# A change to a kernel

A Trainium2 kernel in raw Bass. Each change is traced through the code before it is run; then its result is given, and at the end why.

## The inputs

From the reference program:

~~~python
kernel_name = 'mk_flamingo_gated_d2_seqx_r8_fbb3c4'
~~~

The reference program's inputs, by name, type and shape:

~~~text
x: float32 [16, 128, 256]
ctx_2048: float32 [16, 128, 256]
g_xattn: float32 [2]
g_ffn: float32 [2]
L0_ffn_W_syn: float32 [1024, 256]
L0_ffn_b_syn: float32 [1024]
L0_ffn_W_out: float32 [256, 1024]
L0_ffn_b_out: float32 [256]
L0_ffn_gamma: float32 [256]
L0_ffn_beta: float32 [256]
L1_xattn_ssm_kernel: float32 [16, 256]
L1_xattn_D: float32 [16]
L1_ffn_gate_w: float32 [64, 256]
L1_ffn_w_gate_up: float32 [64, 352, 256]
L1_ffn_w_down: float32 [64, 256, 176]
L1_ffn_ws_gate_up: float32 [704, 256]
L1_ffn_ws_down: float32 [256, 352]
~~~

## The kernel

This version passes the check below. Parts that the changes do not touch are left out, as marked.

~~~python
import concourse.bass as bass
from concourse import mybir
from contextlib import ExitStack
def build(nc, x, ctxn, ctxT, ctxH, toep, gates_in, wsynT, woutT, bsyn, bout, gamma, beta, ssm_D,
          gateT, wexp, wd1, wsgu, wsd, out):
    f32, bf16, i32, u32 = mybir.dt.float32, mybir.dt.bfloat16, mybir.dt.int32, mybir.dt.uint32
    ALU = mybir.AluOpType
    ACT = mybir.ActivationFunctionType
    AX = mybir.AxisListType
    P = 128
    NT = 16
    D = 256
    N = 1024
# ... lines 14 to 20 left out
    FAR = 60.0
    BIG = 2.0 ** 64
    SIG = 13.3
    DENS = N * 0.1755
    NTD = 8
    T = NT * P
    E = 64
    K = 6
    F = 176
    F1 = F - P
    GU = 368
    CAP = 256
    ROW = 272
    CT, CE, CW = D, D + 1, D + 1 + K
    FS = [(0, P), (P, P), (2 * P, 96)]
    FSH = 352
    MAXB = 96
    NPAIR = NT // 2
    WS = 8
    ODD = 64
    TAKEN = -3e38
    PARTS = (128, 128, 112, 112, 96, 96, 96, 96)
    STEPS = ((16, 32.0), (32, 32.0))
# ... lines 44 to 50 stand in the diff
    acc_heads = [a_[0:T, :].rearrange("(b h j) d -> h b j d", h=NH, j=HD) for a_ in acc]
    acc_lines = [a_[0:T, :].rearrange("(p r) d -> p r d", r=NT) for a_ in acc]
    out_lines = out.rearrange("b l d -> (b l) d").rearrange("(p r) d -> p r d", r=NT)
    with ExitStack() as ctx:
        def sb(name, shape, dt=f32):
            return ctx.enter_context(nc.sbuf_tensor(name, shape, dt))
        def sem(name):
            return ctx.enter_context(nc.semaphore(name))
        X = sb("X", [P, NT, D])
        Z = sb("Z", [P, NT * N])
        z = Z[:, :].rearrange("p (t n) -> p t n", n=N)
        prods = Z[:, 9920:9920 + 2048]
        kv = Z[:, 7168:7168 + 4 * NT * NCOL].rearrange("p (a m b r) -> p a m b r", a=2, m=2, b=NT)
        kv_st = Z[:, 12256:12256 + 6 * NT * NCOL].rearrange("p (a m b r) -> p a m b r", a=3, m=2, b=NT)
        qx = Z[:, 0:2 * NT * NH * WIDE].rearrange("p (l b h w) -> p l b h w", l=2, b=NT, h=NH)
        H2 = sb("H2", [P, NT, D])
        qT = sb("qT", [P, 2, NT, P])
        wt = sb("wt", [P, 4, N])
        wsyn = wt[:, 0:2, :]
        wout = wt[:, 2:4, :].rearrange("p a n -> p (a n)").rearrange("p (c d) -> p c d", c=8)
        hh = sb("hh", [P, 4, N])
        hidden, hidT = hh[:, 0:2, :], hh[:, 2:4, :]
        attn = hidT[:, 0, :].rearrange("p (a e d) -> p a e d", a=2, e=2)
        qn = hidT[:, 1, 0:512].rearrange("p (a d) -> p a d", a=2)
        vTs = hidT[:, 1, 512:1024].rearrange("p (a e s) -> p a e s", a=2, e=2)
        ctx_s = sb("ctx_s", [P, 2, D])
# ... lines 77 to 80 left out
        hs = sb("hs", [P, 2, D])
        hTs = sb("hTs", [P, 2, 2, P])
        bsyn_b = sb("bsyn_b", [P, N])
        bout_b = sb("bout_b", [P, D])
        gam_b = sb("gam_b", [P, D])
        bet_b = sb("bet_b", [P, D])
# ... lines 87 to 105 left out
        wcut = sb("wcut", [P, 2])
        wneg = sb("wneg", [P, 2])
        spread = sb("spread", [P, 2])
        thr = sb("thr", [P, NT])
        cnt = sb("cnt", [P, NT])
        cnt_1 = sb("cnt_1", [P, NT])
        cnt_2 = sb("cnt_2", [P, NT])
        thr_2 = sb("thr_2", [P, NT])
        step_2 = sb("step_2", [P, 2])
        lo = sb("lo", [P, NT]); clo = sb("clo", [P, NT])
        hi = sb("hi", [P, NT]); chi = sb("chi", [P, NT])
        up = sb("up", [P, NT], u32); dn = sb("dn", [P, NT], u32)
        t1 = sb("t1", [P, NT]); t2 = sb("t2", [P, NT]); t3 = sb("t3", [P, NT])
        m8 = sb("m8", [P, 2, 8])
        hib = sb("hib", [P, NT]); below = sb("below", [P, NT])
        m9 = sb("m9", [P, NT, 9])
        m9s = sb("m9s", [P, NT, 9])
        bad = sb("bad", [P, 1])
        bad_i = sb("bad_i", [P, 1], i32)
        H = Z[:, 12032:12032 + NT * ROW].rearrange("p (t d) -> p t d", t=NT)
        back = [b.rearrange("p (t d) -> p t d", t=NT) for b in (qT[:, :, :, :].rearrange("p l b i -> p (l b i)"), Z[:, 0:NT * D])]
        H2f = H2[:, :, :].rearrange("p t d -> p (t d)")
        shid = H2f[:, 0:1536].rearrange("p (a c t) -> p a c t", a=2, c=3)
# ... lines 129 to 134 stand in the diff
        xTs = qTf.rearrange("p (u k t) -> p u k t", u=NPAIR, k=2)
        xT = xTs[:, 0:2]
        base = xTs.rearrange("p u k t -> p u (k t)")
        wtf = wt[:, :, :].rearrange("p a n -> p (a n)")
        wsgu_sb = wtf[:, 0:2 * 2 * FSH].rearrange("p (k f) -> p k f", k=2)
        wgu_sb = w_sb[:, :, 0:2 * GU].rearrange("p a (k f) -> p a k f", k=2)
        wd0_sb = w_sb[:, :, 2 * GU:2 * GU + D]
        wd1_sb = wtf[:, 1408:1408 + WS * D].rearrange("p (a d) -> p a d", a=WS)
        hidf = hidden[:, :, :].rearrange("p a n -> p (a n)")
        hid0 = hidf[:, 0:512].rearrange("p (a t) -> p a t", a=2)
        hid1 = hidf[:, 512:1024].rearrange("p (a t) -> p a t", a=2)
        hidTf = hidT[:, :, :].rearrange("p a n -> p (a n)")
        kv_sq = qTf[:, 0:4 * NT * NCOL].rearrange("p (a m b r) -> p a m b r", a=2, m=2, b=NT)
        kvb = sb("kvb", [P, 2, 2 * NT * NCOL])
        co_1 = sb("co_1", [P, 2 * NT * NCOL])
        co = [wtf[:, 0:2 * NT * NCOL], co_1[:, :]]
        kvbf = kvb[:, :, :].rearrange("p a n -> p (a n)")
        wraw = [Z[:, 0:2 * N].rearrange("p (a n) -> p a n", a=2), kvbf[:, 0:2 * N].rearrange("p (a n) -> p a n", a=2)]
        quarters = [hidTf[:, 0:1024], hidTf[:, 1024:2048], kvbf[:, 0:1024], kvbf[:, 1024:2048]]
        y_sb = hidTf.rearrange("p (a b d) -> p a b d", a=4, b=2)
        fill = sb("fill", [P, 2, ROW])
        wsd_sb = sb("wsd_sb", [P, 3, D])
        gate_sb = sb("gate_sb", [P, 2, E])
# ... lines 158 to 165 left out
        order_f = tables[:, 5 * E:6 * E]
# ... lines 167 to 181 left out
        e6 = sb("e6", [P, 2, 2, K])
# ... lines 183 to 188 left out
        slot = sb("slot", [P, NT, K], i32)
        wsel = sb("wsel", [P, 4, 2, K])
        wtok = sb("wtok", [P, 8, 2])
        toki = sb("toki", [P, 8, 2], i32)
# ... lines 193 to 275 left out
        filled = sem("filled")
# ... lines 277 to 295 left out
        guA_done = sem("guA_done")
        guC_done = sem("guC_done")
        silA_done = sem("silA_done")
        silC_done = sem("silC_done")
        y_done = sem("y_done")
        y_ready = sem("y_ready")
        tok_ready = sem("tok_ready")
        ov_vals = sem("ov_vals")
        ov_sums = sem("ov_sums")
        ov_ready = sem("ov_ready")
        padded = sem("padded")
        gcol_ready = sem("gcol_ready")
        o_w = [sem("o_w0"), sem("o_w1")]
        o_col = sem("o_col")
        o_tok = sem("o_tok")
        o_x = [sem("o_x0"), sem("o_x1")]
        o_free = sem("o_free")
        o_T = sem("o_T")
        o_Tr = sem("o_Tr")
        o_gu = sem("o_gu")
        o_silu = sem("o_silu")
        o_hid = sem("o_hid")
        o_y = sem("o_y")
# ... lines 319 to 327 stand in the diff
        head_in = [sem("head_in0"), sem("head_in1")]
        tick = {n: sem("tick_" + n) for n in ("pool", "dve", "sp", "pe", "act")}
        def alone(eng, name):
            eng.sem_inc(tick[name], 1)
        def there(t):
            return type(t) is not int or 0 <= t < NT
        def later(t):
            return type(t) is not int or t >= 2
        EARLY, LATE = 6, NT - 2
        def pipeline(eng, first, last, body):
            for b in range(first, EARLY):
                body(b, b % 2)
            with eng.Fori(EARLY // 2, LATE // 2) as i:
                body(2 * i, 0)
                body(2 * i + 1, 1)
            for b in range(LATE, last + 1):
                body(b, b % 2)
        block = ctx.enter_context(nc.Block())
        def bc(ap, n):
            return ap.rearrange("(a n) -> a n", a=1).to_broadcast([P, n])
        @block.sync
        def _(sp):
            def load_x(c):
# ... lines 351 to 392 left out
                else:
                    sp.wait_ge(kvq_out[h % 2], 16 * ((h - EARLY_HEADS) // 2) + 16)
                sp.dma_start(dst, kv_rows[h]).then_inc(done, 16)
            def load_early(i):
                load_toep(2 * i, i % 2)
                load_products(2 * i, kvb[:, i % 2], kv_in[i % 2])
            def load_even(i):
                sp.wait_ge(co_out[i % 2], 16 * (i // 2) + 16)
                sp.dma_start(kv[:, 0].rearrange("p m b r -> p (m b r)"), co_rows[i]).then_inc(kv_in[0], 16)
            def load_odd(i):
                load_toep(2 * i + 1, i % 2)
                load_products(2 * i + 1, kv[:, 1].rearrange("p m b r -> p (m b r)"), kv_in[1])
            sp.wait_ge(w_ready, 2)
            load_early(0)
            load_early(1)
            sp.dma_start(gate_sb[:, :, :], gateT).then_inc(gate_in, 16)
            sp.dma_start(wsd_sb[:, 0:2, :], wsd[0:2 * P, :].rearrange("(c p) d -> p c d", p=P)).then_inc(ws_in, 16)
            sp.dma_start(wsd_sb[0:96, 2, :], wsd[2 * P:FSH, :]).then_inc(ws_in, 16)
            for i in range(NPAIR):
                if i + 2 < NPAIR:
                    sp.wait_ge(conv_done, i + 1)
                    load_early(i + 2)
                sp.wait_ge(co_ready, i + 1)
# ... lines 416 to 422 stand in the diff
            for b in range(NT):
                for e in range(5 * b, min(5 * b + 5, E)):
                    sp.dma_start(rows_v[e, 0:CAP, :].rearrange("(p b) d -> p (b d)", b=2),
                                 fill[:, :, :].rearrange("p b d -> p (b d)")).then_inc(filled, 16)
                sp.wait_ge(var4_ready, b + 1)
                sp.dma_start(x_rows.rearrange("(h b j) d -> b h j d", b=NT, j=HD)[b], X[:, b, :]).then_inc(rows_out, 16)
                if b == NT // 2 - 1:
                    sp.wait_ge(hid_ready, 10)
                    load_even(0)
                    load_odd(0)
            def seed_rows(u):
                sp.wait_ge(x3_done, u + 1)
                for t in range(2 * u, 2 * u + 2):
                    sp.dma_start(acc_heads[0][t], X[:, t, :]).then_inc(seeded, 16)
            def seed_base(w):
                sp.wait_ge(base_ready, w + 1)
                for q in range(2):
                    sp.dma_start(acc_heads[1][2 * w + q], base[:, w, q * D:(q + 1) * D]).then_inc(seeded, 16)
            def load_xh(g):
                sp.dma_start(X[:, 4 * g:4 * g + 4, :],
                             x_rows[4 * g * P:4 * (g + 1) * P, :].rearrange("(t p) d -> p t d", p=P)).then_inc(x_in[g], 16)
            sp.wait_ge(hs_ready, 2 * NT)
            sp.wait_ge(rows_out, 16 * NT)
# ... lines 446 to 464 left out
            def expert_at(r):
                alone(sp, "sp")
                return sp.value_load(order_i[0:1, bass.ds(r, 1)], min_val=0, max_val=E - 1)
            def load_rows(r, s, p):
                sp.dma_start(xs_sb[0:p, s].rearrange("p b d -> p (b d)"),
# ... lines 470 to 478 left out
                load_weights(expert_at(s), s, w_in[s])
            seed_base(NPAIR - 1)
            sp.wait_ge(scattered, 16 * NT * K)
            for s in range(4):
                load_rows(s, s, PARTS[0])
            for s in range(4, WS):
                load_weights(expert_at(s), s, w_in[s])
            def next_rows(r, s, p):
                sp.wait_ge(tok_ready, r - 3)
                sp.wait_ge(xT_full, r - 3)
                load_rows(r, s, p)
            def refill(i, near, far):
                for g in range(0, WS, 2):
                    for j in range(2):
                        next_rows(WS * i + 6 + g + j, (g + 2 + j) % 4, near if g < 2 else far)
                    for j in range(2):
                        sp.wait_ge(y_done, WS * i + g + j + 1)
                        load_weights(expert_at(WS * i + WS + g + j), g + j, w_in[g + j])
            for r in range(4, 6):
                next_rows(r, r % 4, PARTS[0])
            for lo_, hi_ in ((0, 1), (1, 2), (2, 3), (3, 4), (4, 7)):
                with sp.Fori(lo_, hi_) as i:
# ... lines 501 to 506 stand in the diff
            n = sp.value_load(nov_i[0:1, 0:1], min_val=1, max_val=MAXB // 2)
            sp.wait_ge(padded, 32 * n)
            alone(sp, "sp")
            with sp.Fori(0, n) as b:
                for j in range(2):
                    e = sp.value_load(eb_i[0:1, 0, bass.ds(2 * b + j, 1)], min_val=0, max_val=E - 1)
                    row = sp.value_load(eb_i[0:1, 1, bass.ds(2 * b + j, 1)], min_val=0, max_val=E * T)
                    if j == 0:
                        sp.wait_ge(o_yr, 2 * b + 1)
# ... lines 516 to 524 stand in the diff
            alone(sp, "sp")
            for c in range(4):
                sp.dma_start(back[0][:, 4 * c:4 * c + 4, :], acc_lines[0][:, 4 * c:4 * c + 4, :]).then_inc(back_in[c], 16)
            for c in range(4):
                sp.wait_ge(sum_done, c + 1)
                sp.dma_start(out_lines[:, 4 * c:4 * c + 4, :], back[0][:, 4 * c:4 * c + 4, :]).then_inc(rows_out, 16)
            sp.wait_ge(rows_out, 16 * (NT + 4))
        @block.gpsimd
        def _(pool):
            pool.memset(ident[:, :], 0.0)
            pool.memset(onesf[:, :], 1.0)
            pool.memset(eps2[:, 0:1], 0.0)
            pool.memset(eps2[:, 1:2], 1e-5)
            pool.iota(pid[:, :], pattern=[[0, 1]], base=0, channel_multiplier=1, allow_small_or_imprecise_dtypes=True)
            pool.memset(neghalf[:, :], -0.5).then_inc(p_step, 1)
            pool.wait_ge(p_step, 1)
            pool.affine_select(out=ident[:, :], in_=ident[:, :], compare_op=ALU.not_equal, fill=1.0,
                               base=0, pattern=[[-1, P]], channel_multiplier=1)
            pool.iota(iota9[:, :], pattern=[[1, 9]], base=0, channel_multiplier=0,
                      allow_small_or_imprecise_dtypes=True).then_inc(consts, 1)
            def pow_input(c):
                pool.wait_ge(var_ready, c + 1)
                pool.tensor_tensor(rstd[:, 4 * c:4 * c + 4], mv[:, 4 * c:4 * c + 4, 1], neghalf[:, 0:4], ALU.pow).then_inc(rstd_ready, 1)
# ... lines 548 to 552 left out
            pool.memset(fill[:, :, :], 0.0).then_inc(p_step, 1)
            pool.wait_ge(p_step, 2)
            pool.affine_select(out=tri[:, :], in_=tri[:, :], compare_op=ALU.is_gt, fill=0.0,
                               base=0, pattern=[[1, P]], channel_multiplier=-1)
            pool.affine_select(out=trii[:, :], in_=trii[:, :], compare_op=ALU.is_ge, fill=0.0,
                               base=0, pattern=[[1, E]], channel_multiplier=-1)
            for t_, base, pat, cm in ((iota_e, 0, [[1, E]], 0), (iota_row, 1, [[T, E]], 0),
                                      (dump, E * T, [[0, 1]], 1)):
                pool.iota(t_[:, :], pattern=pat, base=base, channel_multiplier=cm, allow_small_or_imprecise_dtypes=True)
            pow_input(0)
            def pow_tile(t, ready, done):
                pool.wait_ge(ready, t + 1)
                alone(pool, "pool")
                pool.tensor_tensor(rstd[:, bass.ds(t, 1)], mv[:, t, 1:2], neghalf[:, 0:1], ALU.pow).then_inc(done, 1)
# ... lines 567 to 598 left out
            pool.iota(fill[:, :, CT:CT + 1], pattern=[[P, 2], [0, 1]], base=T, channel_multiplier=1,
# ... lines 600 to 604 left out
                    pool.wait_ge(conv_done, i - 1)
                pool.tensor_scalar(tdiag[:, par, :], ident[:, :], D_b[:, h:h + 1], None, ALU.mult).then_inc(tdiag_ready, 1)
                pool.wait_ge(head_in[par], 16 * (i // 2) + 16)
                pool.wait_ge(tdiag_ready, 2 * i + 1)
                pool.tensor_tensor(tdiag[:, par, :], tdiag[:, par, :], toep_s[:, par, 0, :], ALU.add).then_inc(tdiag_ready, 1)
            def norms(b, par):
                if there(b):
                    pow_tile(b, var3_ready, rstd3_ready)
                if there(b - 1):
                    pow_tile(b - 1, var4_ready, rstd4_ready)
                    pool.wait_ge(rstd4_ready, 3 * b - 2)
                    alone(pool, "pool")
                    pool.tensor_tensor(shift[:, bass.ds(b - 1, 1)], mv[:, b - 1, 0:1], rstd[:, bass.ds(b - 1, 1)], ALU.mult).then_inc(rstd4_ready, 1)
                    pool.wait_ge(rstd4_ready, 3 * b - 1)
                    alone(pool, "pool")
                    pool.tensor_tensor(shift[:, bass.ds(b - 1, 1)], eps2[:, 0:1], shift[:, bass.ds(b - 1, 1)], ALU.subtract).then_inc(rstd4_ready, 1)
            pipeline(pool, 0, NT, norms)
            pool.wait_ge(hid_ready, NT)
            pool.iota(H[:, :, CT:CT + 1], pattern=[[HD, NT], [0, 1]], base=0, channel_multiplier=1,
                      allow_small_or_imprecise_dtypes=True).then_inc(c_done, 1)
            pool.wait_ge(c_done, 2)
            pool.tensor_scalar(H[:, :, CT], H[:, :, CT], row_f[:, 0:1], None, ALU.add)
            pool.memset(H[:, :, CW + K:ROW], 0.0).then_inc(c_done, 1)
# ... lines 628 to 634 stand in the diff
            def scatter(t, k):
                pool.indirect_dma_start(
                    out=xs_rows[:, :],
                    out_offset=bass.IndirectOffsetOnAxis(ap=slot[:, t, k:k + 1], axis=0),
                    in_=H[:, t, :], in_offset=None).then_inc(scattered, 16)
            pow_pair(0)
            for u in range(NPAIR):
                pool.wait_ge(slots_ready, u + 1)
                for k in range(K - 1):
                    scatter(2 * u, k)
                if u + 1 < NPAIR:
                    pow_pair(u + 1)
                scatter(2 * u, K - 1)
                for k in range(K):
                    scatter(2 * u + 1, k)
            pool.wait_ge(ov_ready, 2)
            pool.wait_ge(scattered, 16 * NT * K)
            n = pool.value_load(nov_i[0:1, 0:1], min_val=1, max_val=MAXB // 2)
            with pool.Fori(0, n) as b:
                pool.tensor_copy(gcol[:, :], gidx[:, bass.ds(2 * b, 2)]).then_inc(gcol_ready, 1)
                pool.wait_ge(gcol_ready, b + 1)
                alone(pool, "pool")
                for j in range(2):
                    pool.indirect_dma_start(out=xs_rows[:, :], out_offset=bass.IndirectOffsetOnAxis(ap=gcol[:, j:j + 1], axis=0),
                                            in_=fill[:, j, :], in_offset=None).then_inc(padded, 16)
# ... lines 660 to 683 stand in the diff
                    alone(pool, "pool")
                    pool.indirect_dma_start(
                        out=acc[0][:, :], out_offset=bass.IndirectOffsetOnAxis(ap=toki[:, j, 0:1], axis=0),
                        in_=y_sb[:, j, 0, :], in_offset=None, compute_op=ALU.add).then_inc(o_add, 16)
                    pool.wait_ge(o_add, 32 * b + 16 * j + 16)
                    alone(pool, "pool")
                pool.sem_inc(o_free, 1)
        @block.tensor
        def _(pe):
            pe.wait_ge(consts, 1)
            def scores(b, par):
                pe.wait_ge(ctx_in[par], 16 * (b - par) + 32)
                pe.wait_ge(qn_ready, b + 1)
                if later(b):
                    pe.wait_ge(attn_ready, b - 1)
                for e in range(2):
                    m = pe.matmul(psum[:, par, e * D:(e + 1) * D], ctx_s[:, par, e * P:(e + 1) * P], qn[:, par, :],
                                  start=True, stop=True)
                m.then_inc(sc_done, 1)
            def mix(b, par):
                pe.wait_ge(attn_ready, b + 1)
                pe.wait_ge(v_scaled, b + 1)
                if later(b + 1):
                    pe.wait_ge(x1_done, b)
                for e in range(2):
                    m = pe.matmul(psum[:, 2, 0:D], vTs[:, par, e, :], attn[:, par, e, :], start=(e == 0), stop=(e == 1))
                m.then_inc(pv_done, 1)
            def turn(b, par):
# ... lines 712 to 726 left out
            def first_blocks(b, par):
# ... lines 728 to 742 left out
                if there(b - 2):
                    turn(b - 2, par)
            pipeline(pe, -1, NT + 2, first_blocks)
            def conv(par, first, src):
                w = 8 * NCOL
                for g in range(2):
                    r = [src[:, (16 * m_ + 8 * g) * NCOL:(16 * m_ + 8 * g + 8) * NCOL] for m_ in range(2)]
                    pe.matmul(psum[:, first + g, 0:w], tdiag[:, par, :], r[0], start=True, stop=True)
                    pe.matmul(psum[:, first + 2 + g, 0:w], toep_s[:, par, 1, :], r[0], start=True, stop=False)
                    m = pe.matmul(psum[:, first + 2 + g, 0:w], tdiag[:, par, :], r[1], start=False, stop=True)
# ... lines 753 to 785 left out
            def project(b, par):
# ... lines 787 to 789 left out
                for c in range(8):
                    m = pe.matmul(psum[:, par, 0:D], hidT[:, par, c * P:(c + 1) * P], wout[:, c, :], start=(c == 0), stop=(c == 7))
# ... lines 792 to 807 left out
            def x3_turn(n):
# ... lines 809 to 813 left out
                for q in range(2):
                    pe.matmul(x3p[:, q * D:(q + 1) * D], ident[:, :], X[:, 2 * n + q, :],
                              start=(q == 0), stop=False, skip_group_check=True)
                pe.wait_ge(o3_ready, 2 * n + 2)
                for q in range(2):
                    for l in range(2):
                        r = quarters[(2 * n + q) % 4].rearrange("p (s l t) -> p s l t", s=4, l=2)
                        for s_ in range(4):
                            m = pe.matmul(x3p[:, q * D + l * P:q * D + (l + 1) * P], r[:, s_, l], ident[:, :],
# ... lines 823 to 864 left out
            def shared_down(w):
# ... lines 866 to 868 left out
                for j in range(2):
                    for c, (f0, fw) in enumerate(FS):
                        m = pe.matmul(s_y[:, j * D:(j + 1) * D], shid[0:fw, par, c, j * P:(j + 1) * P],
# ... lines 872 to 913 left out
            def transposes(i, g, p, first):
                e, s, par = WS * i + g, g % 4, g % 2
                pe.wait_ge(xs_in[s], 16 * (2 * i + g // 4) + 16)
                if not first:
                    pe.wait_ge(xT_ready, e - 1)
                for j in range(2):
                    for k in range(2):
                        m = pe.transpose(pT[par][:, (2 * k + j) * p:(2 * k + j + 1) * p],
                                         xs_sb[0:p, s, j, k * P:(k + 1) * P], ident[0:p, 0:p])
                m.then_inc(xT_full, 1)
            def up(i, s, p, first):
# ... lines 925 to 927 left out
                if not first:
# ... lines 929 to 938 left out
            def down_pair(i, s, p):
                pe.wait_ge(xhid_ready, WS * i + s + 2)
                for q in range(2):
                    for j in range(2):
                        pe.matmul(pY[q][0:p, j * D:(j + 1) * D], hid0[:, q, j * p:(j + 1) * p],
                                  wd0_sb[:, s + q, :], start=(j == 0), stop=False, skip_group_check=True)
                for j in range(2):
                    for q in range(2):
                        r = slice(ODD * q, ODD * q + F1)
                        m = pe.matmul(pY[q][0:p, j * D:(j + 1) * D], hid1[r, q, j * p:(j + 1) * p],
# ... lines 949 to 951 left out
            def pair(i, g, p, before):
                h, a, o = i - (g == 0), (g - 2) % WS, p if g else before
# ... lines 954 to 959 left out
            p0 = PARTS[0]
# ... lines 961 to 970 left out
            for lo_, hi_ in PHASES:
                with pe.Fori(lo_, hi_) as i:
                    for g in range(0, WS, 2):
                        pair(i, g, PARTS[lo_], PARTS[lo_ - 1])
            up(E // WS - 1, WS - 1, PARTS[-1], False)
            down_pair(E // WS - 1, WS - 2, PARTS[-1])
            n = pe.value_load(nov_i[0:1, 0:1], min_val=1, max_val=MAXB // 2)
            with pe.Fori(0, n) as b:
                for j in range(2):
                    pe.wait_ge(o_x[j], 16 * b + 16)
                    for k in range(2):
                        m = pe.transpose(pT[j][:, k * P:(k + 1) * P], xs_sb[:, j, 0, k * P:(k + 1) * P], ident[:, :])
# ... lines 983 to 994 left out
                for j in range(2):
                    pe.wait_ge(o_hid, 2 * b + j + 1)
                    pe.matmul(pY[j][:, 0:D], hid0[:, j, 0:P], wd0_sb[:, j, :], start=True, stop=False)
                    r = slice(ODD * j, ODD * j + F1)
                    pe.matmul(pY[j][:, 0:D], hid1[r, j, 0:P], wd1_sb[r, j, :], start=False, stop=True).then_inc(o_y, 1)
        @block.scalar
        def _(act):
            act.dma_start(gates[:, :], bc(gates_in, 4)).then_inc(gates_on, 16)
            for dst, src, n in ((gam_b, gamma, D), (bet_b, beta, D), (bout_b, bout, D), (D_b, ssm_D, NH),
# ... lines 1004 to 1007 left out
            def soft(b, par):
# ... lines 1009 to 1011 left out
                for e in range(2):
                    m = act.activation(attn[:, par, e, :], psum[:, par, e * D:(e + 1) * D], ACT.Exp,
                                       bias=nsmax[:, par, e:e + 1], scale=1.0 / 16, accum_out=asum[:, par, e:e + 1])
                m.then_inc(attn_ready, 1)
            def evac_h(b, par):
# ... lines 1017 to 1019 left out
                act.activation(hTs[:, par], psum[:, 3, 0:D].rearrange("p (k c) -> p k c", k=2), ACT.Copy).then_inc(hT_ready, 1)
# ... lines 1021 to 1075 left out
            with act.Fori(NTD, NT) as t:
                m = act.activation(ajunk[:, t - NTD, :], z[:, t, :], ACT.Sign, bias=thr[:, bass.ds(t, 1)], scale=-1.0,
                                   accum_out=cnt[:, bass.ds(t, 1)])
# ... lines 1079 to 1098 left out
            def query3(b, par):
# ... lines 1100 to 1102 left out
                act.activation(hs[:, par, :], X[:, b, :], ACT.Identity, bias=shift[:, bass.ds(b, 1)],
                               scale=rstd[:, bass.ds(b, 1)]).then_inc(hs_ready, 1)
            def evac_q(b, par):
                act.wait_ge(qT_full, b + 1)
                q = psum[:, 6 + par, 0:D].rearrange("p (l h j) -> p l h j", l=2, j=HD)
# ... lines 1108 to 1124 left out
            def normalise(u):
                act.wait_ge(x3_done, u + 1)
                act.wait_ge(shift_ready, u + 1)
                for t in range(2 * u, 2 * u + 2):
                    m = act.activation(H[:, t, 0:D], X[:, t, :], ACT.Identity, bias=shift[:, t:t + 1], scale=rstd[:, t:t + 1])
# ... lines 1130 to 1133 left out
            def exponents(u):
                par = u % 2
                act.wait_ge(negmax_ready, u + 1)
                for q in range(2):
                    act.activation(e64[:, par, q], lg[:, par, q], ACT.Exp, bias=negmax[:, par, q:q + 1],
                                   accum_out=sum64[:, par, q:q + 1])
                    m = act.activation(e6[:, par, q], top8[:, par, q, 0:K], ACT.Exp, bias=negmax[:, par, q:q + 1])
# ... lines 1141 to 1163 left out
            def evac(e, par, p, first):
                act.wait_ge(xT_full, e + 1)
                if not first:
                    act.wait_ge(guC_done, e - 1)
                act.activation(xT[:, par, :, 0:2 * p], pT[par][:, 0:4 * p].rearrange("p (k c) -> p k c", k=2), ACT.Copy).then_inc(xT_ready, 1)
            def silu(e, par, p, first):
                act.wait_ge(guA_done, e + 1)
                if not first:
# ... lines 1172 to 1175 left out
            for g in range(8):
                evac(g, g % 2, PARTS[0], g < 2)
                if g >= 1:
                    silu(g - 1, (g - 1) % 2, PARTS[0], g < 3)
            for lo_, hi_ in PHASES:
                with act.Fori(lo_, hi_) as i:
                    for g in range(8):
                        evac(8 * i + g, g % 2, PARTS[lo_], False)
                        silu(8 * i + g - 1, (g - 1) % 2, PARTS[lo_] if g else PARTS[lo_ - 1], False)
            silu(E - 1, 1, PARTS[-1], False)
            act.wait_ge(ov_ready, 2)
            n = act.value_load(nov_i[0:1, 0:1], min_val=1, max_val=MAXB // 2)
            with act.Fori(0, n) as b:
# ... lines 1189 to 1196 left out
        def _(dve):
# ... lines 1198 to 1202 left out
            def tiles(lo_, hi_, per, body):
                start = v["at"] + v["k"]
                with dve.Fori(lo_, hi_) as i:
                    v["at"], v["k"] = start + (i - lo_) * per, 0
                    body(i)
                    assert v["k"] == per, (v["k"], per)
                v["at"], v["k"] = start + (hi_ - lo_) * per, 0
            def run(first, last, body):
                with dve.Fori(first, last) as t:
                    body(t).then_inc(v_step, 1)
                v["k"] += last - first
# ... lines 1214 to 1220 left out
            def input_moments(c):
# ... lines 1222 to 1228 left out
                dve.tensor_tensor(mv[:, 4 * c:4 * c + 4, :], mvt[:, 4 * c:4 * c + 4, :], eps2[:, None, :].to_broadcast([P, 4, 2]),
# ... lines 1230 to 1240 left out
            def weight_scale(w, total):
                dve.wait_ge(ones_done, w + 1)
                c = slice(w, w + 1)
                link(dve.tensor_scalar(wsc[:, c], total, 1.0 / (D * N), None, ALU.mult))
# ... lines 1245 to 1264 left out
            def query(b, par):
# ... lines 1266 to 1269 left out
                dve.tensor_scalar(qn[:, par, :], X[:, b, :], mv[:, b, 0:1], rstd[:, bass.ds(b, 1)], ALU.subtract, ALU.mult).then_inc(qn_ready, 1)
# ... lines 1271 to 1281 left out
            def add1(b, par):
                dve.wait_ge(pv_done, b + 1)
                m = dve.scalar_tensor_tensor(X[:, b, :], psum[:, 2, 0:D], tg[:, 0:1], X[:, b, :], ALU.mult, ALU.add)
# ... lines 1285 to 1287 left out
            def norm_h(b, par):
# ... lines 1289 to 1292 left out
                dve.tensor_scalar(hs[:, par, :], X[:, b, :], mv[:, b, 0:1], rstd[:, bass.ds(b, 1)], ALU.subtract, ALU.mult).then_inc(hs_ready, 1)
# ... lines 1294 to 1335 left out
            def dve_pipeline(first, last, per, body):
                for b in range(first, EARLY):
# ... lines 1338 to 1346 left out
            def count(t, at):
                return dve.tensor_scalar(junk[:, t, :], z[:, t, :], at[:, bass.ds(t, 1)], 0.0, ALU.is_ge, ALU.add,
                                         accum_out=cnt[:, bass.ds(t, 1)])
            for a in range(2):
                dve.wait_ge(kvq_out[a], 16 * ((NH - EARLY_HEADS) // 2))
            def bracket(at, first):
                dve.tensor_scalar(up[:, :], cnt[:, :], float(TOPK), None, ALU.is_gt)
                last = dve.tensor_scalar(dn[:, :], cnt[:, :], float(TOPK), None, ALU.is_le)
                if first:
# ... lines 1356 to 1384 left out
            with dve.Fori(0, NTD) as t:
                count(t, thr).then_inc(l_step, 1)
# ... lines 1387 to 1421 left out
            link(dve.tensor_tensor(m9s[:, :, :], iota9[:, None, :].to_broadcast([P, NT, 9]), t1[:, :, None].to_broadcast([P, NT, 9]), ALU.is_equal))
# ... lines 1423 to 1427 left out
            with dve.If(n_bad > 0):
                with dve.Fori(0, NT) as t:
# ... lines 1430 to 1446 left out
                    dve.tensor_copy(thr[:, bass.ds(t, 1)], m8[:, 0, (TOPK - 1) % 8:(TOPK - 1) % 8 + 1]).then_inc(p_step, 1)
# ... lines 1448 to 1451 left out
            def make_hidden(b, par):
                if later(b):
                    dve.wait_ge(hidT_full, b - 1)
                dve.scalar_tensor_tensor(hidden[:, par, :], z[:, b, :], thr[:, bass.ds(b, 1)], z[:, b, :], ALU.is_ge, ALU.mult).then_inc(hid_ready, 1)
            def residual(b, par):
                dve.wait_ge(o_done, b + 1)
                dve.wait_ge(h2b_done, b + 1)
                link(dve.scalar_tensor_tensor(H2[:, b, :], psum[:, par, 0:D], wsc[:, 1:2], H2[:, b, :], ALU.mult, ALU.add))
                moments(H2[:, b, :], b, var3_ready)
            def add2(b):
                dve.wait_ge(rstd3_ready, b + 1)
                link(dve.scalar_tensor_tensor(H2[:, b, :], H2[:, b, :], mv[:, b, 0:1], gam_b[:, :], ALU.subtract, ALU.mult))
                link(dve.scalar_tensor_tensor(X[:, b, :], H2[:, b, :], rstd[:, bass.ds(b, 1)], X[:, b, :], ALU.mult, ALU.add))
# ... lines 1465 to 1477 left out
            def times_q(h):
# ... lines 1479 to 1485 left out
                def q(first):
                    return qx[:, :, :, h:h + 1, first:first + HD].rearrange("p l (g b) a w -> p (l g) b (a w)", g=2)
# ... lines 1488 to 1504 left out
            def x3_moments(n):
# ... lines 1506 to 1510 left out
                dve.tensor_tensor(mv[:, 2 * n:2 * n + 2, :], mvt[:, 2 * n:2 * n + 2, :], eps2[:, None, :].to_broadcast([P, 2, 2]),
# ... lines 1512 to 1516 left out
            def choose(u):
# ... lines 1518 to 1525 left out
                link(dve.tensor_copy(top6[:, par, :, 0:K], top8[:, par, :, 0:K]))
# ... lines 1527 to 1530 left out
                dve.tensor_copy(H[:, 2 * u:2 * u + 2, CE:CE + K], idx8[:, par, :, 0:K])
            def weight_rows(u):
# ... lines 1533 to 1537 left out
                dve.scalar_tensor_tensor(H[:, 2 * u:2 * u + 2, CW:CW + K], e6[:, par], tg[:, 3:4],
                                         den[:, :, 0:1].to_broadcast([P, 2, K]), ALU.mult, ALU.mult)
            def place(u):
# ... lines 1541 to 1543 left out
                link(dve.tensor_tensor(posr[:, :, :], r_rank.rearrange("p (q e) -> p q e", q=2),
                                       iota_row[:, None, :].to_broadcast([P, 2, E]), ALU.add))
# ... lines 1546 to 1550 left out
                dve.tensor_scalar(slot[:, 2 * u:2 * u + 2, :], slotf[:, :, 0:K], -1.0, None, ALU.add).then_inc(slots_ready, 1)
# ... lines 1552 to 1595 left out
            dve.tensor_copy(order_f[:, :], pT[1][:, 2 * E:3 * E])
# ... lines 1597 to 1615 left out
            dve.tensor_scalar(ov_s[:, 5:6], ov_s[:, 1:2], float(T), None, ALU.mult)
            link(dve.tensor_scalar(ov_s[:, 4:5], ov_s[:, 3:4], pid[:, 0:1], -float(P), ALU.subtract, ALU.mult))
            link(dve.tensor_scalar(ov_s[:, 6:7], ov_s[:, 4:5], ov_s[:, 5:6], ov_s[:, 9:10], ALU.add, ALU.add))
            link(dve.tensor_scalar(ov_s[:, 8:9], ov_s[:, 2:3], -1.0, 0.0, ALU.add, ALU.max))
            link(dve.tensor_tensor(ov_s[:, 7:8], ov_s[:, 8:9], ov_s[:, 5:6], ALU.add))
            for r, c in enumerate((6, 7, 1)):
                m = dve.tensor_scalar(bvals[:, r, :], ident[:, :], 0.0, ov_s[:, c:c + 1], ALU.mult, ALU.add)
            m.then_inc(ov_vals, 1)
            shared_hidden(NPAIR - 1, 2)
            dve.wait_ge(ov_sums, 4)
            link(dve.tensor_copy(rows_f[:, :, :], banks[2][:, 0:3 * P].rearrange("p (v b) -> p v b", v=3)))
            link(dve.tensor_scalar(rows_f[:, 0, :], rows_f[:, 0, :], pid[:, 0:1], None, ALU.add))
            dve.tensor_tensor(gvalid[:, :], rows_f[:, 0, :], rows_f[:, 1, :], ALU.is_le)
            link(dve.tensor_scalar(gpad[:, :], rows_f[:, 0, :], dump[:, 0:1], -1.0, ALU.subtract, ALU.mult))
            link(dve.tensor_tensor(gpad[:, :], gpad[:, :], gvalid[:, :], ALU.mult))
            link(dve.tensor_tensor(gidx[:, :], gpad[:, :], rows_f[:, 0, :], ALU.add))
            dve.tensor_copy(eb_i[:, 0, :], rows_f[0:1, 2, :])
            dve.tensor_copy(eb_i[:, 1, :], rows_f[0:1, 0, :])
            link(dve.tensor_scalar(nov_j[:, :], pT[1][:, E - 1:E], 1.0, 1.0, ALU.max, ALU.add))
            dve.tensor_scalar(nov_i[:, :], nov_j[:, :], 1, None, ALU.logical_shift_right).then_inc(ov_ready, 1)
            dve.wait_ge(ov_ready, 2)
            n = dve.value_load(nov_i[0:1, 0:1], min_val=1, max_val=MAXB // 2)
            dve.memset(ovcol[:, 0:1], 0.0).then_inc(o_yr, 1)
            dve.memset(ovcol[:, 1:2], 0.0).then_inc(o_free, 1)
            def weights(i, g, p):
# ... lines 1641 to 1647 stand in the diff
                if not first:
                    dve.wait_ge(y_done, e - 1)
                dve.wait_ge(silA_done, e + 1)
                dve.tensor_tensor(hid0[:, par, 0:2 * p], sil0[:, par, 0:2 * p], pA[par][:, CAP:CAP + 2 * p], ALU.mult)
# ... lines 1652 to 1663 stand in the diff
            for g in range(8):
                weights(0, g, PARTS[0])
# ... lines 1666 to 1687 stand in the diff
                for j in range(2):
                    dve.wait_ge(o_x[j], 16 * b + 16)
                    dve.wait_ge(o_free, b + 1)
                    alone(dve, "dve")
                    dve.scalar_tensor_tensor(wsel[:, j, 0, :], xs_sb[:, j, 0, CE:CE + K], ovcol[:, j:j + 1],
                                             xs_sb[:, j, 0, CW:CW + K], ALU.is_equal, ALU.mult, accum_out=wtok[:, j, 0:1])
                    dve.tensor_copy(toki[:, j, 0:1], xs_sb[:, j, 0, CT:CT + 1]).then_inc(o_tok, 1)
                for j in range(2):
                    dve.wait_ge(o_silu, 2 * b + j + 1)
                    dve.tensor_tensor(hid0[:, j, 0:P], sil0[:, j, 0:P], pA[j][:, P:2 * P], ALU.mult)
                    dve.tensor_tensor(hid1[ODD * j:ODD * j + F1, j, 0:P], sil1[:, j, 0:P], pC[j][64:64 + F1, 0:P], ALU.mult).then_inc(o_hid, 1)
                for j in range(2):
                    dve.wait_ge(o_tok, 2 * b + j + 1)
# ... lines 1701 to 1708 stand in the diff
    import numpy as np
    import concourse.bacc as bacc
    from concourse.bass_utils import run_bass_kernel_spmd
    def toeplitz(k):
        p = np.concatenate([np.zeros((16, 128), k.dtype), k], 1)
        i = np.arange(128)[None, None, :] - np.arange(128)[None, :, None]
        return np.stack([p[:, 128 + i[0]], p[:, 256 + i[0]]], 2).reshape(16, 128, 256)
    def expert_weights(w, down):
        w = w.reshape(64, 352, 2, 128).transpose(0, 3, 2, 1)
        o = np.zeros((64, 128, 2, 368), w.dtype)
        o[..., 0:128] = w[..., 0:128]
        o[..., 128:256] = w[..., 176:304]
        o[..., 256:304] = w[..., 128:176]
        o[..., 320:368] = w[..., 304:352]
        return np.concatenate([o.reshape(64, 128, 736), down[:, 0:128]], 2)
    a = {k: np.asarray(v) for k, v in inputs.items()}
    c = a["ctx_2048"]
    down = a["L1_ffn_w_down"].transpose(0, 2, 1)
    arrays = {
        "x": a["x"],
        "ctxn": c,
        "ctxT": c.transpose(0, 2, 1),
# ... lines 1731 to 1733 left out
        "wsynT": a["L0_ffn_W_syn"].T,
        "woutT": a["L0_ffn_W_out"].T,
# ... lines 1736 to 1744 left out
        "wsd": a["L1_ffn_ws_down"].T,
# ... lines 1746 to 1748 left out
    args = [nc.dram_tensor(n, v.shape, mybir.dt.from_np(v.dtype), kind="ExternalInput").ap() for n, v in arrays.items()]
    args.append(nc.dram_tensor("out_0", (16, 128, 256), mybir.dt.float32, kind="ExternalOutput").ap())
# ... lines 1751 to 1753 left out
~~~

## The check

Each version is built for the chip and then run in the instruction-level simulator with its race detector on. The run must end, and the outputs must be finite and agree with the reference within bounds. A version can fail by a data race, a semaphore race, a deadlock, NaN or inf, wrong values, a read of memory that it has not written, or a refusal by the build. The simulator fills memory that was never written with NaN and refuses most reads of bytes that still belong to an earlier tile.

## Change 1, to the kernel above

~~~diff
--- before.py
+++ after.py
@@ -44,7 +44,11 @@
     PHASES = ((1, 2), (2, 3), (3, 4), (4, 5), (5, 8))
     xs_rows = nc.dram_tensor("xs_rows", (E * T + P, ROW), f32, kind="Internal").ap()
     rows_v = xs_rows[0:E * T, :].rearrange("(e c) d -> e c d", c=T)
-    acc = [nc.dram_tensor(f"acc{i}", (T + 2 * P, D), f32, kind="Internal").ap() for i in range(2)]
+    acc = [nc.dram_tensor(f"acc{i}", (T + 2 * P, D), f32, kind="Internal").ap() for i in range(3)]
+    ALT = 54
+    home = [x % 3 if x < ALT else x % 2 for x in range(E)]
+    def sums_of(a, x):
+        return 32 * home[:x].count(a)
     kv_rows = nc.dram_tensor("kv_rows", (NH, P, 2 * NT * NCOL), f32, kind="Internal").ap()
     co_rows = nc.dram_tensor("co_rows", (NPAIR, P, 2 * NT * NCOL), f32, kind="Internal").ap()
     x_rows = nc.dram_tensor("x_rows", (T, D), f32, kind="Internal").ap()
@@ -129,6 +133,8 @@
         ssil = H2f[:, 1536:3072].rearrange("p (a c t) -> p a c t", a=2, c=3)
         sil0 = H2f[:, 3072:3584].rearrange("p (a t) -> p a t", a=2)
         sil1 = H2f[0:F1, 3584:4096].rearrange("p (a t) -> p a t", a=2)
+        third = [H2f[:, c * 4 * D:(c + 1) * 4 * D] if c < 3 else Z[:, 14208:14208 + 4 * D] for c in range(4)]
+        third = [q.rearrange("p (t d) -> p t d", t=4) for q in third]
         qTf = qT[:, :, :, :].rearrange("p l b i -> p (l b i)")
         xs_sb = Z[:, 4096:4096 + 8 * ROW].rearrange("p (a b d) -> p a b d", a=4, b=2)
         w_sb = Z[:, 6272:6272 + WS * (2 * GU + D)].rearrange("p (a f) -> p a f", a=WS)
@@ -319,9 +325,8 @@
         o_yr = sem("o_yr")
         o_add = sem("o_add")
         sum_done = sem("sum_done")
-        early_in = [sem(f"early_in{c}") for c in range(4)]
         back_in = [sem(f"back_in{c}") for c in range(4)]
-        added = [sem(f"added{q}") for q in range(2)]
+        added = [sem(f"added{q}") for q in range(3)]
         w_in = [sem(f"w_in{s}") for s in range(WS)]
         xs_in = [sem(f"xs_in{s}") for s in range(4)]
         ctx_in = [sem("ctx_in0"), sem("ctx_in1")]
@@ -416,7 +421,9 @@
                 sp.dma_start(co_rows[i], co[i % 2]).then_inc(co_out[i % 2], 16)
                 if i == NPAIR - 1:
                     sp.wait_ge(p_step, 2)
-                    for a_ in acc:
+                    sp.dma_start(acc[2].rearrange("(p r) d -> p r d", r=NT + 2),
+                                 fill[:, 0:1, 0:D].to_broadcast([P, NT + 2, D])).then_inc(filled, 16)
+                    for a_ in acc[0:2]:
                         sp.dma_start(a_[T:T + 2 * P, :].rearrange("(p r) d -> p r d", r=2),
                                        fill[:, 0:1, 0:D].to_broadcast([P, 2, D])).then_inc(filled, 16)
             sp.wait_ge(c_done, 1)
@@ -501,6 +508,9 @@
                     refill(i, PARTS[lo_], PARTS[lo_ + 1])
             for r in range(E - 2, E):
                 next_rows(r, r % 4, PARTS[-1])
+            sp.wait_ge(added[2], sums_of(2, E))
+            for c in range(4):
+                sp.dma_start(third[c], acc_lines[2][:, 4 * c:4 * c + 4, :]).then_inc(back_in[c], 16)
             sp.wait_ge(ov_ready, 2)
             sp.wait_ge(tok_ready, E - 2)
             sp.wait_ge(y_done, E - 2)
@@ -516,9 +526,9 @@
                         alone(sp, "sp")
                     sp.dma_start(xs_sb[:, j, 0, :], xs_rows[bass.ds(row, P), :]).then_inc(o_x[j], 16)
                     load_weights(e, j, o_w[j])
-            sp.wait_ge(added[1], 32 * (E // 2))
+            sp.wait_ge(added[1], sums_of(1, E))
             for c in range(4):
-                sp.dma_start(back[1][:, 4 * c:4 * c + 4, :], acc_lines[1][:, 4 * c:4 * c + 4, :]).then_inc(early_in[c], 16)
+                sp.dma_start(back[1][:, 4 * c:4 * c + 4, :], acc_lines[1][:, 4 * c:4 * c + 4, :]).then_inc(back_in[c], 16)
             sp.wait_ge(o_yr, 2 * n + 1)
             alone(sp, "sp")
             sp.wait_ge(o_add, 32 * n)
@@ -628,7 +638,7 @@
             pool.wait_ge(hidT_full, NT)
             pool.iota(pid_row[:, :], pattern=[[0, P]], base=0, channel_multiplier=1,
                       allow_small_or_imprecise_dtypes=True).then_inc(c_done, 1)
-            pool.wait_ge(filled, 16 * (E + 2))
+            pool.wait_ge(filled, 16 * (E + 3))
             def pow_pair(n):
                 pool.wait_ge(var5_ready, n + 1)
                 pool.tensor_tensor(rstd[:, 2 * n:2 * n + 2], mv[:, 2 * n:2 * n + 2, 1], neghalf[:, 0:2], ALU.pow).then_inc(rstd5_ready, 1)
@@ -660,24 +670,20 @@
                     pool.wait_ge(padded, 32 * b + 16 * j + 16)
                     alone(pool, "pool")
             pool.wait_ge(seeded, 16 * 2 * NT)
-            def add_rows(i, g, p, first):
-                e, s, turn = 8 * i + g, g % 4, 4 * i + g // 2
+            def add_rows(e, p):
+                g, s, a = e % 8, e % 4, home[e]
                 pool.wait_ge(y_ready, e + 1)
                 alone(pool, "pool")
-                if not (first and g < 2):
-                    pool.wait_ge(added[s % 2], 32 * turn)
+                if sums_of(a, e):
+                    pool.wait_ge(added[a], sums_of(a, e))
                     alone(pool, "pool")
                 for j in range(2):
                     pool.indirect_dma_start(
-                        out=acc[s % 2][:, :], out_offset=bass.IndirectOffsetOnAxis(ap=toki[0:p, g, j:j + 1], axis=0),
-                        in_=y_sb[0:p, s, j, :], in_offset=None, compute_op=ALU.add).then_inc(added[s % 2], 16)
-            for g in range(8):
-                add_rows(0, g, PARTS[0], True)
-            for lo_, hi_ in PHASES:
-                with pool.Fori(lo_, hi_) as i:
-                    for g in range(8):
-                        add_rows(i, g, PARTS[lo_], False)
-            pool.wait_ge(added[0], 32 * (E // 2))
+                        out=acc[a][:, :], out_offset=bass.IndirectOffsetOnAxis(ap=toki[0:p, g, j:j + 1], axis=0),
+                        in_=y_sb[0:p, s, j, :], in_offset=None, compute_op=ALU.add).then_inc(added[a], 16)
+            for x in range(E):
+                add_rows(x, PARTS[x // 8])
+            pool.wait_ge(added[0], sums_of(0, E))
             with pool.Fori(0, n) as b:
                 for j in range(2):
                     pool.wait_ge(o_yr, 2 * b + j + 2)
@@ -1641,7 +1647,7 @@
                 e, s = 8 * i + g, g % 4
                 dve.wait_ge(xs_in[s], 16 * (2 * i + g // 4) + 16)
                 for j in range(2):
-                    dve.scalar_tensor_tensor(wsel[0:p, s, j, :], xs_sb[0:p, s, j, CE:CE + K], order_f[0:p, bass.ds(e, 1)],
+                    dve.scalar_tensor_tensor(wsel[0:p, s, j, :], xs_sb[0:p, s, j, CE:CE + K], order_f[0:p, e:e + 1],
                                              xs_sb[0:p, s, j, CW:CW + K], ALU.is_equal, ALU.mult, accum_out=wtok[0:p, g, j:j + 1])
                 dve.tensor_copy(toki[0:p, g, :], xs_sb[0:p, s, :, CT]).then_inc(tok_ready, 1)
             def expert_hidden(e, par, p, first):
@@ -1652,12 +1658,12 @@
                 dve.wait_ge(silC_done, e + 1)
                 dve.tensor_tensor(hid1[ODD * par:ODD * par + F1, par, 0:2 * p], sil1[:, par, 0:2 * p], pC[par][64:64 + F1, 0:2 * p],
                                   ALU.mult).then_inc(xhid_ready, 1)
-            def weigh(i, g, p, first):
-                e, s, par, turn = 8 * i + g, g % 4, g % 2, 4 * i + g // 2
+            def weigh(i, g, p):
+                e, s, par = 8 * i + g, g % 4, g % 2
                 dve.wait_ge(tok_ready, e + 1)
                 dve.wait_ge(y_done, e + 1)
-                if not (first and g < 4):
-                    dve.wait_ge(added[par], 32 * turn - 32)
+                if e >= 4:
+                    dve.wait_ge(added[home[e - 4]], sums_of(home[e - 4], e - 3))
                 for j in range(2):
                     m = dve.tensor_scalar(y_sb[0:p, s, j, :], pY[par][0:p, j * D:(j + 1) * D], wtok[0:p, g, j:j + 1], None, ALU.mult)
                 m.then_inc(y_ready, 1)
@@ -1666,22 +1672,21 @@
                 if g >= 1:
                     expert_hidden(g - 1, (g - 1) % 2, PARTS[0], g < 3)
                 if g >= 2:
-                    weigh(0, g - 2, PARTS[0], True)
-            for lo_, hi_ in PHASES:
-                p, before = PARTS[lo_], PARTS[lo_ - 1]
-                with dve.Fori(lo_, hi_) as i:
-                    for g in range(8):
-                        weights(i, g, p)
-                        expert_hidden(8 * i + g - 1, (g - 1) % 2, p if g else before, False)
-                        if g < 2:
-                            weigh(i - 1, g + 6, before, False)
-                        else:
-                            weigh(i, g - 2, p, False)
+                    weigh(0, g - 2, PARTS[0])
+            for i in range(1, E // 8):
+                p, before = PARTS[i], PARTS[i - 1]
+                for g in range(8):
+                    weights(i, g, p)
+                    expert_hidden(8 * i + g - 1, (g - 1) % 2, p if g else before, False)
+                    if g < 2:
+                        weigh(i - 1, g + 6, before)
+                    else:
+                        weigh(i, g - 2, p)
             expert_hidden(E - 1, 1, PARTS[-1], False)
-            weigh(E // 8 - 1, 6, PARTS[-1], False)
-            weigh(E // 8 - 1, 7, PARTS[-1], False)
-            dve.wait_ge(added[0], 32 * (E // 2) - 32)
-            dve.wait_ge(added[1], 32 * (E // 2) - 32)
+            weigh(E // 8 - 1, 6, PARTS[-1])
+            weigh(E // 8 - 1, 7, PARTS[-1])
+            dve.wait_ge(added[0], sums_of(0, E - 3))
+            dve.wait_ge(added[1], sums_of(1, E - 2))
             with dve.Fori(0, n) as b:
                 dve.tensor_copy(ovcol[:, :], rows_f[:, 2, bass.ds(2 * b, 2)]).then_inc(o_col, 1)
                 dve.wait_ge(o_col, b + 1)
@@ -1701,8 +1706,11 @@
                     dve.wait_ge(o_y, 2 * b + j + 1)
                     dve.tensor_scalar(y_sb[:, j, 0, :], pY[j][:, 0:D], wtok[:, j, 0:1], None, ALU.mult).then_inc(o_yr, 1)
             for c in range(4):
-                dve.wait_ge(early_in[c], 16)
-                dve.wait_ge(back_in[c], 16)
+                dve.wait_ge(back_in[c], 32)
+                rows = back[1][:, 4 * c:4 * c + 4, :]
+                dve.tensor_tensor(rows, rows, third[c], ALU.add)
+            for c in range(4):
+                dve.wait_ge(back_in[c], 48)
                 rows = back[0][:, 4 * c:4 * c + 4, :]
                 dve.tensor_tensor(rows, rows, back[1][:, 4 * c:4 * c + 4, :], ALU.add).then_inc(sum_done, 1)
 def kernel(**inputs):
~~~

### Trace

1. The hunks, in order:
   - `acc` grows from 2 to 3 DRAM tensors. `home` and `sums_of` are new.
   - `third` adds views of H2f [0:3072] and Z [14208:15232].
   - `early_in` is dropped, and `added` has 3 semaphores.
   - SP zeroes all of `acc[2]` with +16 on `filled`.
   - SP waits for `added[2]`, then loads `third[c]` with `back_in[c]` +16.
   - SP's `added[1]` wait uses `sums_of(1, E)`. `back[1]` loads now increment `back_in[c]`.
   - Pool waits `filled` for 16*(E + 3).
   - Pool's `add_rows` is unrolled over 64 experts with `acc[home[e]]`.
   - DVE's `order_f` index is static.
   - DVE's `weigh` waits on the home of e-4, its loop is unrolled, and the two tail waits change.
   - The final sum waits `back_in[c]` 32, adds `third` into `back[1]`, then waits 48 and adds into `back[0]`.

2. Distribution. For x < 54, `x % 3` gives 18 experts to each home. For 54 to 63, `x % 2` gives 5 more to homes 0 and 1. The totals are 23, 23 and 18, so the final counts are 736, 736 and 576. `added[2]` reaches 576 after expert 53 (53 % 3 = 2). All 64 experts are covered.

3. Zeroing `acc[2]`. T + 2P = 2304 = 128 * 18, and NT + 2 = 18, so the shapes agree. The source `fill[:, 0:1, 0:D]` is zeroed before `p_step` 2, which SP waits for. The later iota writes column CT = 256, outside 0:256. The DMAs on `filled` are 64 row fills (5 per b, capped at E), 2 tails and this one: 67 = E + 3. Pool waits for the full total before any add, so no accumulate meets unwritten DRAM or runs beside the zero fill.

4. Does `add_rows` keep accumulates on one tensor apart?
   - e=0, 1, 2 have homes 0, 1, 2 and `sums_of` = 0, so there is no wait.
   - e=3 has home 0 and waits `added[0]` >= 32.
   - e=30 has home 0 with ten earlier ones and waits 320.
   - e=54 has home 0 and waits 576.
   - e=63 has home 1 with 22 earlier and waits 704.

   Each wait is the whole count issued so far on that semaphore, and the next two DMAs are issued only after it. No partial count can stand in for another DMA. The Trainium skill warns that an accumulate beside another access of the same bytes loses data; across experts the wait closes this. Within one expert, j = 0 and 1 carry different rows, and their dump rows differ by P through the iota pattern [P, 2].

5. Is `y_sb` slot e % 4 free in `weigh`? For e=4 the wait is `added[0]` >= `sums_of(0, 1)` = 32. For e=20, e-4 = 16 has home 1; experts 1, 4, 7, 10, 13, 16 give 192. For e=63, expert 59 has home 1; 18 + 3 = 21 gives 672. Each wait includes expert e-4 in full. It is also reachable, because Pool needs only `y_ready` up to e-3 for it, already given. No deadlock follows.

6. Is `toki[:, g]` overwritten while expert e-8's scatter reads it? `weights` for e runs after `weigh(e-3)`, and `weigh(e-4)` waited for expert e-8. That closes it for `wtok` too.

7. DVE tail waits. `sums_of(0, 61)` = 32 * (18 + 4) = 704 covers expert 60, which used slot 0. `sums_of(1, 62)` = 704 covers expert 61, slot 1. Of what Pool's adds read, the overflow loop writes `y_sb[:, 0]` and `y_sb[:, 1]` only, plus `toki` columns 0 and 1, whose last users 56 and 57 were waited for by `weigh(60)` and `weigh(61)`. Sound.

8. Are the `third` bytes free?
   - `w_sb` ends at 6272 + 8 * 992 = 14208, exactly where `third[3]` starts. H spans 12032 to 16384, and SP has waited `scattered` for 16 * NT * K.
   - `third[0..2]` lies over `shid` and `ssil` (0:3072); `sil0` starts at 3072 and is not touched. The last shared result leads to `base_ready`, `seed_base(NPAIR - 1)` and `seeded`, which Pool awaits before its first add. SP's `added[2]` wait therefore follows it. `shared_down`'s full body is left out, but this chain carries its consumer.

9. The static operand `order_f[0:p, e:e + 1]` is a [p, 1] scalar at the same address as before. The DVE loop covers i = 1 to 7 with `PARTS[i]`, matching the old phases. This closes.

10. The final semaphores. On `back_in[c]` SP issues three DMAs:
    - `sp.dma_start(third[c], ...)` +16 after `added[2]`;
    - `sp.dma_start(back[1]...)` +16 after `added[1]`;
    - `sp.dma_start(back[0]...)` +16 after `o_yr` 2n+1 and `o_add` 32n.

    DVE runs `dve.wait_ge(back_in[c], 32)` and then reads `back[1]` and `third[c]`. Can the third DMA's increments meet that 32? SP never waits on `back_in`, and DVE's last `o_yr` increment comes before this wait, so nothing makes the `back[0]` load wait for DVE to pass it. If `third` gives 16 and `back[0]` gives 16 while `back[1]` is outstanding, the wait passes. A mixture such as 16 + 10 + 6 does the same.

11. Does queue order rescue it? All three are on SP's HWDGE queue. The Trainium skill says of DMA engines that completion is not FIFO per issuing engine. It also says two DMAs in flight sharing one semaphore let a wait pass on the later one's partial increments. The overflow loop usually gives `back[1]` time to land, but that is time and not an ordering. The overflow Pool and DVE work waits on `o_*`, `gcol`, `padded` and `added`, none of which follows the completion of `back[1]`. The removed `early_in[c]` was what told the two loads apart. The suspicion stands: a wait at 32 on a semaphore whose unordered increments run to 48.

12. Same-engine order. The first loop's `dve.tensor_tensor(rows, rows, third[c], ALU.add)` increments nothing, and the second loop reads `back[1]` with only `back_in` 48 awaited, which says nothing of that write. The Trainium skill says DRAIN does not make a same-engine read-after-write safe, though one intervening DVE op removed the stale read. Here three other adds lie between write and read for each c. On silicon it would likely be right, but no semaphore orders it, and elsewhere the kernel uses `link` for such pairs. This is a second, later possible fault, a data race on `back[1]`.

13. Weighing. The accumulator split, counts, slots and aliased bytes hold. The 32 wait on `back_in[c]` is the first defective point DVE meets; the unlinked read of `back[1]` comes only after 48. The shared semaphore is a structural fault on every schedule even where the values come out right, so the forecast is a semaphore race, with the data race second.

Verdict before the run: it fails with a semaphore race (chance of passing: 8 in 100).

### Result

The version failed with a semaphore race.

~~~text
SemaphoreRace: SP (I-2480) increments semaphore 224:back_in0 from 32 to 48 and is not ordered after DVE (I-10411)'s wait for it >= 32, which can be met by SP (I-2468) (incremented it to 32) and also by this update: on hardware the wait may pass after either.
~~~

## Trying a fix

Step 10 found it: DVE I-10411 is the wait at 32, SP I-2468 likely the `back[1]` load and I-2480 the `back[0]` load, lifting `back_in0` to 48. The `back[0]` loads must follow DVE's first sums, which also cures step 12's unordered read.

~~~diff
--- before.py
+++ after.py
@@ -534,8 +534,9 @@
             sp.wait_ge(o_add, 32 * n)
             alone(sp, "sp")
+            sp.wait_ge(sum_done, 4)
             for c in range(4):
                 sp.dma_start(back[0][:, 4 * c:4 * c + 4, :], acc_lines[0][:, 4 * c:4 * c + 4, :]).then_inc(back_in[c], 16)
             for c in range(4):
-                sp.wait_ge(sum_done, c + 1)
+                sp.wait_ge(sum_done, c + 5)
                 sp.dma_start(out_lines[:, 4 * c:4 * c + 4, :], back[0][:, 4 * c:4 * c + 4, :]).then_inc(rows_out, 16)
             sp.wait_ge(rows_out, 16 * (NT + 4))
@@ -1709,5 +1710,5 @@
                 dve.wait_ge(back_in[c], 32)
                 rows = back[1][:, 4 * c:4 * c + 4, :]
-                dve.tensor_tensor(rows, rows, third[c], ALU.add)
+                dve.tensor_tensor(rows, rows, third[c], ALU.add).then_inc(sum_done, 1)
             for c in range(4):
                 dve.wait_ge(back_in[c], 48)
~~~

All four waits at 32 now precede `sum_done` 4, hence every third load. The later wait at 48 also follows the first sums, ordering the `back[1]` reads. No semaphore is added. Both earlier loads precede SP's new wait, so no cycle forms. `sum_done` ends at 8, and the output waits become 5 to 8. A fault in left-out users of the `third` bytes is the remaining risk. Chance of passing: 87 in 100.

The patched version passed the check.

The passing run confirms that the fault is gone in the simulator; the patched version was not run on a chip. The patch cures it but adds more order than needed: every `back[0]` load waits for all four first sums, which gives up their overlap. "The `back[0]` loads must follow DVE's first sums" is too strong, since a separate semaphore for them, plus a signal on the first sums that DVE awaits before its second sums, would also do. No run tested the step 12 order alone.

## Why change 1 failed

The rule behind the message: a wait must not be meetable by a later update that is ordered neither after the wait nor after the increments it counted. Before the change, `early_in[c]` and `back_in[c]` each carried one load, awaited at its full 16. The change put three loads on `back_in[c]`, and nothing ordered the `back[0]` load after DVE's wait at 32 or after the completion of the `back[1]` load. By the DMA rule that step 11 rests on, a chip could be harmed too: DVE could add a `back[1]` whose bytes have not all landed. No chip run shows it.

The trace in hindsight. Steps 10 and 11 decided it, and they hold. The split in step 2 (23, 23 and 18 experts), the 67 fills in step 3 and the waits of 704 in step 7 recount correctly. Step 8's claim that the shared expert is finished rests partly on left-out lines; the patched version keeps those views and the wait before their loads, and it passed in the simulator. Step 12's second fault, the unsignalled write of `back[1]`, was not reported in the failing run. In the patched version the first sums increment `sum_done`, SP waits for 4 before the `back[0]` loads, and DVE's wait at 48 carries that order to its second sums.

To carry over. When loads that had separate semaphores are merged onto one, check for every wait below its final total that each later DMA which it does not count is ordered after that wait, or after the increments that the wait counts. Otherwise wait for the full total or keep the semaphores apart.
